# Reordered drain of the pipelined attention and feed-forward kernel: the tail order on the scalar, tensor and vector engines, and the wait-absorbing pad

A Trainium2 kernel in raw Bass, reviewed for correctness before it was run.

## The reference

~~~python
import numpy as np
import jax
import jax.numpy as jnp
def _softmax(x, axis=-1):
    return jax.nn.softmax(x, axis=axis)
def _gelu(x):
    return jax.nn.gelu(x, approximate=True)
def _silu(x):
    return jax.nn.silu(x)
def _sigmoid(x):
    return jax.nn.sigmoid(x)
def _layernorm(x, axis=-1, eps=1e-05):
    m = jnp.mean(x, axis=axis, keepdims=True)
    v = jnp.var(x, axis=axis, keepdims=True)
    return (x - m) / jnp.sqrt(v + eps)
def _scatter_add(tgt, idx, src, axis=0):
    return tgt.at[idx].add(src)
def _segment_sum(src, seg, n):
    return jax.ops.segment_sum(src, seg, n)
kernel_name = 'mk_flamingo_gated_d1_seqx_r8_dba243'
def setup_inputs(seed: int=0):
    np.random.seed(seed)
    _w = jnp.asarray
    def _rec_inputs():
        import jax
        import jax.numpy as jnp
        _rk = jax.random.key(seed)
        x = -0.0003929 + 0.9999 * jax.random.normal(jax.random.fold_in(_rk, 1), (4, 256, 256), jnp.float32)
        _lenS = 256 - jax.random.randint(jax.random.fold_in(_rk, 7), (4,), 0, max(1, 256 // 4) + 1, jnp.int32)
        _lenS2 = 256 - jax.random.randint(jax.random.fold_in(_rk, 8), (4,), 0, max(1, 256 // 4) + 1, jnp.int32)
        _ctx_2048P = jax.random.normal(jax.random.fold_in(_rk, 11), (4, 16, 256), jnp.float32)
        _ctx_2048c = jax.random.dirichlet(jax.random.fold_in(_rk, 511), 0.3 * jnp.ones((16,), jnp.float32), (4, 256))
        _ctx_2048t = jnp.einsum('bsk,bkd->bsd', _ctx_2048c, _ctx_2048P)
        _ctx_2048t = _ctx_2048t * jax.lax.rsqrt(jnp.mean(jnp.square(_ctx_2048t)) + 1e-12) * 0.953939
        ctx_2048 = -1.39393e-06 + 0.999914 * (_ctx_2048t + 0.3 * jax.random.normal(jax.random.fold_in(_rk, 611), (4, 256, 256), jnp.float32))
        itok_BxS_0_1023 = jax.random.randint(jax.random.fold_in(_rk, 12), (4, 256), 0, 128, jnp.int32)
        _g = jax.random.normal(jax.random.fold_in(_rk, 9001), (2, 1), jnp.float32)
        _g = jnp.sign(_g) * jnp.maximum(jnp.abs(_g), 1.0) + (_g == 0) * 1.0
        g_xattn = _g[0]
        g_ffn = _g[1]
        return (x, ctx_2048, itok_BxS_0_1023, g_xattn, g_ffn)
    x, ctx_2048, itok_BxS_0_1023, g_xattn, g_ffn = _rec_inputs()
    def _L0_xattn_setup():
        import jax, jax.numpy as jnp
        import numpy as np
        B, Lq, Lk = (2, 512, 128)
        Q_DIM, KV_DIM = (256, 256)
        H, HD = (16, 128)
        KVC, QC, R = (64, 96, 64)
        LOOKBACK = 8
        NEG = -1e+30
        def _rope(x, L):
            half = x.shape[-1] // 2
            inv_freq = 1.0 / 10000.0 ** (jnp.arange(half, dtype=jnp.float32) / half)
            ang = jnp.arange(L, dtype=jnp.float32)[:, None] * inv_freq
            cos, sin = (jnp.cos(ang), jnp.sin(ang))
            x1, x2 = (x[..., :half], x[..., half:])
            return jnp.concatenate([x1 * cos - x2 * sin, x1 * sin + x2 * cos], axis=-1)
        key = jax.random.key(seed)
        ks = jax.random.split(key, 11)
        def w(k, shape, fan_in):
            return jax.random.normal(k, shape, jnp.float32) / np.sqrt(fan_in).astype(np.float32)
        return {'q': jax.random.normal(ks[0], (B, Lq, Q_DIM), jnp.float32), 'kv': jax.random.normal(ks[1], (B, Lk, KV_DIM), jnp.float32), 'seg_id': jnp.sort(jax.random.randint(ks[2], (B, Lq), 0, Lk), axis=-1), 'W_kvc': w(ks[3], (KV_DIM, KVC), KV_DIM), 'W_dq': w(ks[4], (Q_DIM, QC), Q_DIM), 'W_uq': w(ks[5], (QC, H * HD), QC), 'W_qr': w(ks[6], (QC, H * R), QC), 'W_uk': w(ks[7], (KVC, H * HD), KVC), 'W_kr': w(ks[8], (KVC, R), KVC), 'W_uv': w(ks[9], (KVC, H * HD), KVC), 'W_o': w(ks[10], (H * HD, Q_DIM), H * HD)}
    _L0_xattn_all = _L0_xattn_setup()
    _L0_xattn_in = {k: v for k, v in _L0_xattn_all.items() if k in ('W_kvc', 'W_dq', 'W_uq', 'W_qr', 'W_uk', 'W_kr', 'W_uv', 'W_o')}
    del _L0_xattn_all
    def _L0_ffn_setup():
        import jax, jax.numpy as jnp
        import numpy as np
        EPS = 1e-05
        def rms_norm(x):
            return x * jax.lax.rsqrt(jnp.mean(x * x, axis=-1, keepdims=True) + EPS)
        def act_quant(x):
            scale = 127.0 / jnp.clip(jnp.max(jnp.abs(x), axis=-1, keepdims=True), 1e-05)
            q = jnp.clip(jnp.round(x * scale), -128.0, 127.0) / scale
            return x + jax.lax.stop_gradient(q - x)
        def weight_quant(w):
            scale = 1.0 / jnp.clip(jnp.mean(jnp.abs(w)), 1e-05)
            q = jnp.clip(jnp.round(w * scale), -1.0, 1.0) / scale
            return w + jax.lax.stop_gradient(q - w)
        def bitlinear158(x, w, b):
            xq = act_quant(rms_norm(x))
            wq = weight_quant(w)
            return jnp.einsum('bsd,od->bso', xq, wq) + b
        def layer_norm(x, g, b):
            mu = jnp.mean(x, axis=-1, keepdims=True)
            var = jnp.mean((x - mu) ** 2, axis=-1, keepdims=True)
            return (x - mu) * jax.lax.rsqrt(var + EPS) * g + b
        key = jax.random.key(seed)
        ks = jax.random.split(key, 3)
        d, inner = (256, 1024)
        x = jax.random.normal(ks[0], (4, 256, d), dtype=jnp.float32)
        w1 = jax.random.normal(ks[1], (inner, d), dtype=jnp.float32) * 0.02
        b1 = jnp.zeros((inner,), jnp.float32)
        ln_g = jnp.ones((inner,), jnp.float32)
        ln_b = jnp.zeros((inner,), jnp.float32)
        w2 = jax.random.normal(ks[2], (d, inner), dtype=jnp.float32) * 0.02
        b2 = jnp.zeros((d,), jnp.float32)
        return {'x': x, 'w1': w1, 'b1': b1, 'ln_g': ln_g, 'ln_b': ln_b, 'w2': w2, 'b2': b2}
    _L0_ffn_all = _L0_ffn_setup()
    _L0_ffn_in = {k: v for k, v in _L0_ffn_all.items() if k in ('w1', 'b1', 'ln_g', 'ln_b', 'w2', 'b2')}
    del _L0_ffn_all
    return {'x': x, 'ctx_2048': ctx_2048, 'itok_BxS_0_1023': itok_BxS_0_1023, 'g_xattn': g_xattn, 'g_ffn': g_ffn, 'L0_xattn_W_kvc': _L0_xattn_in['W_kvc'], 'L0_xattn_W_dq': _L0_xattn_in['W_dq'], 'L0_xattn_W_uq': _L0_xattn_in['W_uq'], 'L0_xattn_W_qr': _L0_xattn_in['W_qr'], 'L0_xattn_W_uk': _L0_xattn_in['W_uk'], 'L0_xattn_W_kr': _L0_xattn_in['W_kr'], 'L0_xattn_W_uv': _L0_xattn_in['W_uv'], 'L0_xattn_W_o': _L0_xattn_in['W_o'], 'L0_ffn_w1': _L0_ffn_in['w1'], 'L0_ffn_b1': _L0_ffn_in['b1'], 'L0_ffn_ln_g': _L0_ffn_in['ln_g'], 'L0_ffn_ln_b': _L0_ffn_in['ln_b'], 'L0_ffn_w2': _L0_ffn_in['w2'], 'L0_ffn_b2': _L0_ffn_in['b2']}
def reference(x, ctx_2048, itok_BxS_0_1023, g_xattn, g_ffn, L0_xattn_W_kvc, L0_xattn_W_dq, L0_xattn_W_uq, L0_xattn_W_qr, L0_xattn_W_uk, L0_xattn_W_kr, L0_xattn_W_uv, L0_xattn_W_o, L0_ffn_w1, L0_ffn_b1, L0_ffn_ln_g, L0_ffn_ln_b, L0_ffn_w2, L0_ffn_b2):
    import jax
    import jax.numpy as jnp
    def _L0_xattn_ref(q, kv, seg_id, W_kvc, W_dq, W_uq, W_qr, W_uk, W_kr, W_uv, W_o):
        import jax, jax.numpy as jnp
        import numpy as np
        B, Lq, Lk = (2, 512, 128)
        Q_DIM, KV_DIM = (256, 256)
        H, HD = (16, 128)
        KVC, QC, R = (64, 96, 64)
        LOOKBACK = 8
        NEG = -1e+30
        def _rope(x, L):
            half = x.shape[-1] // 2
            inv_freq = 1.0 / 10000.0 ** (jnp.arange(half, dtype=jnp.float32) / half)
            ang = jnp.arange(L, dtype=jnp.float32)[:, None] * inv_freq
            cos, sin = (jnp.cos(ang), jnp.sin(ang))
            x1, x2 = (x[..., :half], x[..., half:])
            return jnp.concatenate([x1 * cos - x2 * sin, x1 * sin + x2 * cos], axis=-1)
        b, lq, _ = q.shape
        lk = kv.shape[1]
        kv_c = kv @ W_kvc
        q_c = q @ W_dq
        q_nope = (q_c @ W_uq).reshape(b, lq, H, HD).transpose(0, 2, 1, 3)
        q_rope = (q_c @ W_qr).reshape(b, lq, H, R).transpose(0, 2, 1, 3)
        k_nope = (kv_c @ W_uk).reshape(b, lk, H, HD)
        v = (kv_c @ W_uv).reshape(b, lk, H, HD)
        k_rope = kv_c @ W_kr
        q_rope = _rope(q_rope, lq)
        k_rope = _rope(k_rope, lk)
        scale = 1.0 / np.sqrt(HD + R).astype(np.float32)
        scores = (jnp.einsum('bhqd,bkhd->bhqk', q_nope, k_nope) + jnp.einsum('bhqr,bkr->bhqk', q_rope, k_rope)) * scale
        k_ids = jnp.arange(lk)[None, None, :]
        qs = seg_id[:, :, None]
        good = (k_ids <= qs) & (k_ids >= qs - LOOKBACK)
        scores = jnp.where(good[:, None, :, :], scores, NEG)
        attn = jax.nn.softmax(scores, axis=-1)
        out = jnp.einsum('bhqk,bkhd->bqhd', attn, v).reshape(b, lq, H * HD)
        return out @ W_o
    def _L0_ffn_ref(x, w1, b1, ln_g, ln_b, w2, b2):
        import jax, jax.numpy as jnp
        import numpy as np
        EPS = 1e-05
        def rms_norm(x):
            return x * jax.lax.rsqrt(jnp.mean(x * x, axis=-1, keepdims=True) + EPS)
        def act_quant(x):
            scale = 127.0 / jnp.clip(jnp.max(jnp.abs(x), axis=-1, keepdims=True), 1e-05)
            q = jnp.clip(jnp.round(x * scale), -128.0, 127.0) / scale
            return x + jax.lax.stop_gradient(q - x)
        def weight_quant(w):
            scale = 1.0 / jnp.clip(jnp.mean(jnp.abs(w)), 1e-05)
            q = jnp.clip(jnp.round(w * scale), -1.0, 1.0) / scale
            return w + jax.lax.stop_gradient(q - w)
        def bitlinear158(x, w, b):
            xq = act_quant(rms_norm(x))
            wq = weight_quant(w)
            return jnp.einsum('bsd,od->bso', xq, wq) + b
        def layer_norm(x, g, b):
            mu = jnp.mean(x, axis=-1, keepdims=True)
            var = jnp.mean((x - mu) ** 2, axis=-1, keepdims=True)
            return (x - mu) * jax.lax.rsqrt(var + EPS) * g + b
        h = jax.nn.silu(bitlinear158(x, w1, b1))
        h = jax.nn.gelu(h, approximate=False)
        h = layer_norm(h, ln_g, ln_b)
        return bitlinear158(h, w2, b2)
    x = x + jnp.tanh(g_xattn[0]) * _L0_xattn_ref(_layernorm(x, axis=-1), ctx_2048, itok_BxS_0_1023, L0_xattn_W_kvc, L0_xattn_W_dq, L0_xattn_W_uq, L0_xattn_W_qr, L0_xattn_W_uk, L0_xattn_W_kr, L0_xattn_W_uv, L0_xattn_W_o)
    x = x + jnp.tanh(g_ffn[0]) * _L0_ffn_ref(_layernorm(x, axis=-1), L0_ffn_w1, L0_ffn_b1, L0_ffn_ln_g, L0_ffn_ln_b, L0_ffn_w2, L0_ffn_b2)
    return x
_drawn_inputs = setup_inputs
def setup_inputs(seed=0):
    import zlib
    import numpy as np
    out = dict(_drawn_inputs(seed))
    spreads = {'L0_ffn_b1': (0.0, 0.1),
     'L0_ffn_ln_g': (1.0, 0.2),
     'L0_ffn_ln_b': (0.0, 0.1),
     'L0_ffn_b2': (0.0, 0.1)}
    factors = {}
    for name, (base, spread) in spreads.items():
        noise = np.random.default_rng([zlib.crc32(name.encode()), seed]).standard_normal(out[name].shape)
        drawn = base * np.exp(spread * noise) if base else spread * noise
        out[name] = jnp.asarray(drawn.astype(out[name].dtype))
    for name, factor in factors.items():
        out[name] = (out[name] * factor).astype(out[name].dtype)
    return out
~~~

## The kernel before

This version passed the check below.

Parts that the change does not touch are left out, as marked.

~~~python
from contextlib import ExitStack
import numpy as np
import concourse.bass as bass
from concourse import mybir
B, S, D = 4, 256, 256
H, HD, R = 16, 128, 64
KVC, QC = 64, 96
INNER = 1024
LOOKBACK = 8
P = 128
TILES = S // P
DC = D // P
IC = INNER // P
PAIRS = H // 2
GROUP = 4
STEPS = H // GROUP
F = B * TILES
N = F * STEPS
AHEAD = 2
SCALE = float(1.0 / np.sqrt(np.float32(HD + R)))
NEG = -1e30
EPS = 1e-5
MAGIC = 12582912.0
LIFT = 20480.0
QMAX = 127.0
EYE, COS, SIN, CONSTS = 0, P, P + 2 * S, P + 3 * S
REST = B - 1
# ... lines 28 to 42 left out
    half = R // 2
    ctx = rows("ctx_2048", B, TILES, P, DC, P).transpose(4, 1, 3, 0, 2)
    wkr = rows("L0_xattn_W_kr", KVC, R)
    wkr_swap = np.concatenate([wkr[:, half:], wkr[:, :half]], 1)
    wqr = rows("L0_xattn_W_qr", QC, PAIRS, 2, R)
    wqr_swap = np.concatenate([wqr[..., half:], wqr[..., :half]], 3)
    wkvc = rows("L0_xattn_W_kvc", DC, P, KVC).transpose(1, 0, 2)
    wfold = np.concatenate([rows("L0_xattn_W_uq", QC, H, HD).transpose(2, 1, 0),
                            rows("L0_xattn_W_uk", KVC, H, HD).transpose(2, 1, 0)], 2)
    wmo = np.concatenate([rows("L0_xattn_W_uv", KVC, H, HD).transpose(2, 1, 0),
                          rows("L0_xattn_W_o", H, HD, D).transpose(1, 0, 2)], 2)
    gates = np.concatenate([rows("g_xattn", 1), rows("g_ffn", 1)])
    return {
        "x": rows("x", F, P, D).transpose(1, 0, 2),
        "ctx_first": ctx[:, :, :, 0, :],
        "ctx_rest": ctx[:, :, :, 1:, :].reshape(P, TILES, DC, REST * P),
        "seg": rows("itok_BxS_0_1023", F, P).transpose(1, 0),
        "gates": np.broadcast_to(gates, (P, 2)),
        "wdq": rows("L0_xattn_W_dq", DC, P, QC).transpose(1, 0, 2),
        "wkvc": np.concatenate([wkvc, wkvc], 2),
        "wkr": np.stack([np.concatenate([wkr, wkr], 1), np.concatenate([wkr_swap, wkr_swap], 1)], 1),
        "wrope": np.concatenate([wqr.reshape(QC, STEPS, 2 * P), wqr_swap[:, :, ::-1, :].reshape(QC, STEPS, 2 * P)], 2),
        "wfold": wfold,
        "wmo": wmo,
        "w1": rows("L0_ffn_w1", INNER, DC, P).transpose(2, 1, 0),
        "w2": rows("L0_ffn_w2", D, IC, P).transpose(2, 1, 0),
        "b1": rows("L0_ffn_b1", INNER), "ln_g": rows("L0_ffn_ln_g", INNER),
        "ln_b": rows("L0_ffn_ln_b", INNER), "b2": rows("L0_ffn_b2", D),
        "consts": shape_constants(),
    }
def build(nc, src, out):
    fp32, bf16, i16, i32 = mybir.dt.float32, mybir.dt.bfloat16, mybir.dt.int16, mybir.dt.int32
    ALU, ACT, AX = mybir.AluOpType, mybir.ActivationFunctionType, mybir.AxisListType
    KT = S // P
    with ExitStack() as stack:
        def sb(name, shape, dt=fp32):
            return stack.enter_context(nc.sbuf_tensor(name, shape, dt))
        def ps(name, shape, dt=fp32):
            return stack.enter_context(nc.psum_tensor(name, shape, dt))
        def sem(name):
            return stack.enter_context(nc.semaphore(name))
        x_all = sb("x_all", [P, F, D])
        ctx_first = sb("ctx_first", [P, KT, DC, P])
        ctx_rest = sb("ctx_rest", [P, KT, DC, REST * P])
        seg_i = sb("seg_i", [P, F], i32)
        cst = sb("cst", [P, CONSTS])
        wdq = sb("wdq", [P, DC, QC])
        wkvc = sb("wkvc", [P, DC, 2 * KVC])
        wkr = sb("wkr", [KVC, 2, 2 * R])
        wfold = sb("wfold", [HD, H, QC + KVC])
        wmo = sb("wmo", [HD, H, KVC + D])
        w1_sb = sb("w1_sb", [P, DC * INNER])
        w2_sb = sb("w2_sb", [P, IC * D])
        b1_bc = sb("b1_bc", [P, INNER])
        g_bc = sb("g_bc", [P, INNER])
        lb_bc = sb("lb_bc", [P, INNER])
        b2_bc = sb("b2_bc", [P, D])
        gates = sb("gates", [P, 2])
        wrope = sb("wrope", [QC, STEPS, 4 * P])
        wcat = sb("wcat", [QC, PAIRS, 2, P])
        m_sb = sb("m_sb", [P, PAIRS, D])
        w1T = sb("w1T", [P, DC, INNER], bf16)
        w2T = sb("w2T", [P, IC, D], bf16)
        eye_b = sb("eye_b", [P, P], bf16)
        ones = sb("ones", [P, P])
        half_neg = sb("half_neg", [P, F])
        half = sb("half", [P, 1])
        eps = sb("eps", [P, F])
        pad = sb("pad", [P, 2])
        iota = sb("iota", [P, S])
        mask = sb("mask", [P, KT, F, P], bf16)
        seg_f = sb("seg_f", [P, F])
        neg_seg = sb("neg_seg", [P, F])
        far = sb("far", [P, F])
        farthest = sb("farthest", [P, 2])
        wide = sb("wide", [1, 1], i32)
        tgate = sb("tgate", [P, 2])
        wabs = sb("wabs", [P, 2])
        wmean = sb("wmean", [P, 2])
        winv = sb("winv", [P, 2])
        wdeq = sb("wdeq", [P, 2])
        prob_room = sb("prob_room", [P, 2 * GROUP * KT * P])
        probT_room = sb("probT_room", [P, 2 * KT * GROUP * P])
        xn = sb("xn", [P, TILES, D])
        xnT = sb("xnT", [P, DC, S])
        a_stats = sb("a_stats", [P, F, 6])
        a_mv = sb("a_mv", [P, F, 2])
        a_var = sb("a_var", [P, F])
        a_root = sb("a_root", [P, F])
        qcT = sb("qcT", [QC, B * S])
        kcat = sb("kcat", [P, B, 2, S])
        kvc1 = sb("kvc1", [P, KT, B, KVC])
        key_turned_room = sb("key_turned_room", [P, REST, P])
        qcat = sb("qcat", [P, STEPS, 2, 2, P])
        turned = sb("turned", [P, 2, S])
        prob_narrow = prob_room[:, :].rearrange("p (n h s) -> p n h s", n=2 * KT, h=GROUP)
        prob_wide = prob_room[:, :].rearrange("p (n h s) -> p n h s", n=2, h=GROUP)
        probT = probT_room[:, :].rearrange("p (n t h s) -> p n t h s", n=2, t=KT, h=GROUP)
        neg_max = sb("neg_max", [P, 2, GROUP])
        esum = sb("esum", [P, 2, GROUP])
        rsum = sb("rsum", [P, 2, GROUP])
        latT = sb("latT", [P, PAIRS, P])
        x_stats = sb("x_stats", [P, 6])
        x_mv = sb("x_mv", [P, 2])
        x_small = sb("x_small", [P, 9])
        xl = sb("xl", [P, D])
        xqT = sb("xqT", [P, DC, P], bf16)
        z = sb("z", [P, 2, INNER])
        h_stats = sb("h_stats", [P, 12])
        h_mv = sb("h_mv", [P, 2])
        h_small = sb("h_small", [P, 9])
        h = sb("h", [P, 2, INNER])
        hqT = sb("hqT", [P, IC, P], bf16)
        junk = sb("junk", [P, INNER], bf16)
        y = sb("y", [P, D])
        VAR, RSTD, SQ, MS, RRMS, AMAX, YMAX, FLOOR, QMUL = range(9)
        halves = [slice(i * INNER // 2, (i + 1) * INNER // 2) for i in range(2)]
        x_deq = sb("x_deq", [P, 1])
        h_deq = sb("h_deq", [P, 1])
        def xs(i):
            return x_small[:, i:i + 1]
        def hs(i):
            return h_small[:, i:i + 1]
        bank_pair = ps("bank_pair", [P, 512])
        bank_swap = ps("bank_swap", [P, 512])
        bank_score = ps("bank_score", [P, 2, 512])
        bank_prob = ps("bank_prob", [P, 512])
        bank_lat = ps("bank_lat", [P, 512])
        bank_ff = ps("bank_ff", [P, 2, 512])
        in_sems = {n: sem("in_" + n) for n in (
            "eye", "rope", "x0", "x1", "x2", "x3", "ctx_first0", "ctx_first1", "ctx_rest0", "ctx_rest1", "seg", "gates", "wdq", "wkvc",
            "wkr", "wrope0", "wrope1", "wrope2", "wrope3", "wfold0", "wfold1", "wfold2", "wfold3", "wmo0", "wmo1", "wmo2", "wmo3",
            "w1", "w2", "b1", "ln_g", "ln_b", "b2")}
        out_stored = sem("out_stored")
        consts_made = sem("consts_made")
        mask_made = sem("mask_made")
        far_ready = sem("far_ready")
# ... lines 180 to 470 left out
        def _(act):
# ... lines 472 to 546 left out
            def sum_squares(c):
                act.wait_ge(h_ready, c + 1)
                nc.scalar.activation(junk[:, :], h[:, slot(c), :], ACT.Square, scale=float(INNER) ** -0.5,
                                     accum_out=hs(SQ)).then_inc(h_sumsq, 1)
            def copy_h(c):
                act.wait_ge(hqT_ready, c + 1)
                if c > 0:
                    act.wait_ge(down_ready, c)
                nc.scalar.activation(hqT[:, :, :], turned_bank(c).bitcast(i16).rearrange("p (c s) -> p c s", c=IC),
                                     ACT.Copy, bias=-LIFT).then_inc(hqT_copied, 1)
            def copy_latT(f, k):
                act.wait_ge(lat_ready, step_no(f, k) + 1)
                if f > 0:
                    act.wait_ge(attn_ready, f)
                nc.scalar.copy(latT[:, 2 * k:2 * k + 2, :],
                               bank_lat[:, 0:2 * P].rearrange("p (j s) -> p j s", j=2)).then_inc(latT_copied, 1)
            def copy_probT(f, k, kts):
                n = step_no(f, k)
                if n >= 2:
                    act.wait_ge(lat_ready, n - 1)
                for kt in range(kts):
                    act.wait_ge(probT_ready, n * kts + kt + 1)
                    nc.scalar.copy(probT[:, k % 2, kt, :, :],
                                   bank_prob[:, :].rearrange("p (h s) -> p h s", h=GROUP)).then_inc(probT_copied, 1)
            def exponentials(f, k, kts):
                n = step_no(f, k)
                src = score_banks(k, kts)
                act.wait_ge(max_done, n + 1)
                if n >= prob_slots(kts):
                    act.wait_ge(probT_ready, (n - prob_slots(kts) + 1) * kts)
                if n >= 2:
                    act.wait_ge(rsum_done, n - 1)
                for j in range(GROUP):
                    last = nc.scalar.activation(prob_of(n, kts)[:, j, :], src[:, j, :], ACT.Exp,
                                                bias=neg_max[:, k % 2, j:j + 1], accum_out=esum[:, k % 2, j:j + 1])
                last.then_inc(exp_done, 1)
            def main(kts):
                lag = turn_lag(kts)
                for kt in range(1, kts):
                    square_dists(kt)
                for item in range(1, 2 * kts):
                    copy_latents(item, kts)
                    copy_keys(item, kts)
                def body(f):
                    for k in range(STEPS):
                        if step_no(f, k) >= lag + 1:
                            copy_latT(*behind(f, k, lag + 1))
                        if step_no(f, k) >= lag:
                            copy_probT(*behind(f, k, lag), kts)
                        if k == 1 and there(f, 2):
                            gelu(f - 2)
                        if k == 2 and there(f, 3):
                            copy_h(f - 3)
                        if 2 <= step_no(f, k) < B + 1:
                            copy_x(step_no(f, k) - 1)
                        if k == 3 and there(f, 1):
                            copy_x1(f - 1)
                        exponentials(f, k, kts)
                        prepare(f, k)
                        if k == 2 and there(f, 1):
                            centre_x(f - 1)
                        if k == 0 and there(f, 2):
                            tanh(f - 2)
                        if k == 3 and there(f, 2):
                            sum_squares(f - 2)
                def after():
                    copy_latT(F - 1, STEPS - 1 - lag)
                    for k in range(STEPS - lag, STEPS):
                        copy_probT(F - 1, k, kts)
                        copy_latT(F - 1, k)
                        if k == STEPS - lag:
                            tanh(F - 2)
                    copy_h(F - 3)
                    gelu(F - 2)
                    centre_x(F - 1)
                    copy_x1(F - 1)
                    sum_squares(F - 2)
                    tanh(F - 1)
                    gelu(F - 1)
                    copy_h(F - 2)
                    sum_squares(F - 1)
                    copy_h(F - 1)
                run_tiles(body, after)
            choose(act, main)
        @block.tensor
        def _(pe):
            pe.wait_ge(in_sems["eye"], 16)
            def transpose_inputs(b):
                pe.wait_ge(xn_ready, b + 1)
                if b >= 1:
                    pe.wait_ge(qc_copied, b)
                for t in range(TILES):
                    for c in range(DC):
                        last = nc.tensor.transpose(bank_ff[:, 1, c * S + t * P:c * S + (t + 1) * P],
                                                   xn[:, t, c * P:(c + 1) * P], eye)
                last.then_inc(xT_ready, 1)
            def queries(b):
                if b == 0:
                    pe.wait_ge(in_sems["wdq"], 16)
                pe.wait_ge(xT_copied, b + 1)
                for c in range(DC):
                    last = nc.tensor.matmul(bank_ff[0:QC, 1, 0:S], wdq[:, c, :], xnT[:, c, :], start=(c == 0), stop=(c == DC - 1))
                last.then_inc(qc_ready, 1)
            def latents(item, kts):
                lo, hi = key_batches(item, kts)
                kt, n = item % kts, (hi - lo) * P
                ctx = ctx_first if lo == 0 else ctx_rest
                if item == 0:
                    pe.wait_ge(in_sems["wkvc"], 16)
                else:
                    pe.wait_ge(kvk_copied, item)
                pe.wait_ge(in_sems[f"ctx_{'first' if lo == 0 else 'rest'}{kt}"], 16)
                for c in range(DC):
                    last = nc.tensor.matmul(bank_ff[:, 0, 0:n], wkvc[:, c, :], ctx[:, kt, c, :], start=(c == 0), stop=(c == DC - 1))
                last.then_inc(kvc_ready, 1)
            def keys(item, kts):
                lo, hi = key_batches(item, kts)
                kt, n = item % kts, (hi - lo) * P
                at = slice(kt * P, (kt + 1) * P)
                if item == 0:
                    pe.wait_ge(in_sems["wkr"], 16)
                else:
                    pe.wait_ge(keys_turned, item)
                pe.wait_ge(kvc_copied, item + 1)
                for i in range(2):
                    last = nc.tensor.matmul(bank_score[:, i, 0:n], wkr[:, i, :], kcat[0:KVC, lo:hi, 0, at], start=True, stop=True)
                last.then_inc(keys_ready, 1)
                for b in range(lo, hi):
                    last = nc.tensor.transpose(bank_ff[:, 0, (b - lo) * KVC:(b - lo + 1) * KVC], kcat[0:KVC, b, 0, at], eye[0:KVC, 0:KVC])
                last.then_inc(kvk_ready, 1)
            def fold(i):
                pe.wait_ge(in_sems[f"wfold{i}"], 16)
                if i >= 2:
                    pe.wait_ge(fold_copied, i - 1)
                for j in range(GROUP):
                    last = nc.tensor.matmul(fold_bank(i)[0:QC, j * KVC:(j + 1) * KVC], wfold[:, GROUP * i + j, 0:QC],
                                            wfold[:, GROUP * i + j, QC:QC + KVC], start=True, stop=True)
                last.then_inc(fold_ready, 1)
            def project(f, k):
                s = step_no(f, k)
                if f == 0:
                    pe.wait_ge(fold_copied, k + 1)
                    pe.wait_ge(rope_placed, k + 1)
                if s > 0:
# ... lines 691 to 804 left out
            def transpose_h(c):
                pe.wait_ge(hq_ready, c + 1)
                if c < F - 3:
                    pe.wait_ge(silu_done, 2 * c + 4)
                elif c == F - 3:
                    pe.wait_ge(pair_turned, N)
                elif c == F - 2:
                    pe.wait_ge(y_done, F - 2)
                dst, low = turned_bank(c).bitcast(bf16), low_words(h[:, slot(c), :])
                for j in range(IC):
                    last = nc.tensor.transpose(dst[:, j * P:(j + 1) * P], low[:, j * P:(j + 1) * P], eye_b[:, :])
                last.then_inc(hqT_ready, 1)
            def down(c):
                pe.wait_ge(hqT_copied, c + 1)
                if c == 0:
                    pe.wait_ge(wq_ready, 2)
                for j in range(IC):
                    last = nc.tensor.matmul(turned_bank(c)[:, 0:D], hqT[:, j, :], w2T[:, j, :], start=(j == 0), stop=(j == IC - 1))
                last.then_inc(down_ready, 1)
            def feed_forward_mid(f, k, lag):
                if k == 1 and there(f, 3):
                    transpose_h(f - 3)
                if k == 2 and there(f, 1) and lag == 2:
                    attn_out(f - 1, range(STEPS - 1, STEPS))
            def feed_forward_end(f, k, lag):
                if k == 1 and there(f, 1):
                    attn_out(f - 1, range(STEPS + 1 - lag))
                if k == 2 and there(f, 3):
                    down(f - 3)
                if k == 3 and there(f, 1):
                    up(f - 1)
            def main(kts):
                lag = turn_lag(kts)
                for item in range(1, 2 * kts):
                    latents(item, kts)
                    if item == 1:
                        project(0, 1)
                    keys(item, kts)
                fold(2)
                fold(3)
                def body(f):
                    for k in range(STEPS):
                        n = step_no(f, k)
                        if n == 0:
                            pe.wait_ge(mask_made, kts)
                            pe.wait_ge(keys_turned, 2 * kts)
                        if n == 1:
                            pe.wait_ge(kvk_copied, 2 * kts)
                        if f < F:
                            scores(f, k, kts)
                        if 2 <= n < B + 1:
                            transpose_inputs(n - 1)
                        if k == 3 and there(f, 1):
                            transpose_x(f - 1)
                        if n >= lag:
                            transpose_probs(*behind(f, k, lag), kts)
                        if n + AHEAD < N:
                            project(*ahead(f, k))
                        feed_forward_mid(f, k, lag)
                        if n >= lag:
                            values(*behind(f, k, lag), kts)
                        feed_forward_end(f, k, lag)
                        prepare_end(f, k)
                def after():
                    for k in range(STEPS - lag, STEPS):
                        transpose_probs(F - 1, k, kts)
                        if k == STEPS - 1:
                            attn_out(F - 1, range(STEPS - lag))
                            transpose_h(F - 3)
                        values(F - 1, k, kts)
                    attn_out(F - 1, range(STEPS - lag, STEPS))
                    down(F - 3)
                    transpose_x(F - 1)
                    up(F - 1)
                    transpose_h(F - 2)
                    down(F - 2)
                    transpose_h(F - 1)
                    down(F - 1)
                run_tiles(body, after)
            choose(pe, main)
        @block.vector
        def _(dve):
            links = {"n": 0}
            def link(ins):
                links["n"] += 1
                ins.then_inc(dve_link, 1)
                dve.wait_ge(dve_link, links["n"])
            nc.vector.memset(half_neg[:, :], -0.5)
            nc.vector.memset(half[:, :], 0.5)
            nc.vector.memset(eps[:, :], EPS)
            nc.vector.memset(ones[:, :], 1.0).then_inc(consts_made, 1)
            mid = (P - 1) / 2
            dve.wait_ge(in_sems["seg"], 16)
            link(nc.vector.tensor_copy(seg_f[:, :], seg_i[:, :]))
            nc.vector.tensor_scalar(neg_seg[:, :], seg_f[:, :], -1.0, None, ALU.mult).then_inc(seg_ready, 1)
            link(nc.vector.tensor_scalar(far[:, :], seg_f[:, :], mid, None, ALU.subtract))
            link(nc.vector.tensor_tensor(far[:, :], far[:, :], far[:, :], ALU.mult))
            nc.vector.tensor_reduce(farthest[:, 0:1], far[:, :], AX.X, ALU.max).then_inc(far_ready, 1)
            def input_moments(b):
                lo, hi = b * TILES, (b + 1) * TILES
                dve.wait_ge(in_sems[f"x{b}"], 16)
                for f in range(lo, hi):
                    last = nc.vector.bn_stats(a_stats[:, f, :], x_all[:, f, :])
                link(last)
                for f in range(lo, hi):
                    last = nc.vector.bn_aggr(a_mv[:, f, :], a_stats[:, f, :])
                link(last)
                nc.vector.tensor_scalar(a_var[:, lo:hi], a_mv[:, lo:hi, 1], EPS, None, ALU.add).then_inc(a_var_ready, 1)
            def input_norm(b):
                dve.wait_ge(a_root_ready, b + 1)
                if b >= 1:
                    dve.wait_ge(xT_ready, b)
                for t in range(TILES):
                    f = b * TILES + t
                    last = nc.vector.tensor_scalar(xn[:, t, :], x_all[:, f, :], a_mv[:, f, 0:1], a_root[:, f:f + 1],
                                                   ALU.subtract, ALU.mult)
                last.then_inc(xn_ready, 1)
            def turn_keys(item, kts):
                lo, hi = key_batches(item, kts)
                shape = [R, hi - lo, P]
                at = slice(item % kts * P, item % kts * P + P)
                straight, crossed = (bank_score[:, i, 0:(hi - lo) * P].rearrange("p (b s) -> p b s", s=P) for i in range(2))
                dve.wait_ge(keys_ready, item + 1)
                nc.vector.tensor_tensor(kcat[KVC:P, lo:hi, 0, at], straight[KVC:P, :, :],
                                        cos_tab[KVC:P, 0:1, at].broadcast_to(shape), ALU.mult)
                nc.vector.tensor_tensor(kcat[0:R, lo:hi, 1, at], straight[0:R, :, :],
                                        cos_tab[0:R, 1:2, at].broadcast_to(shape), ALU.mult)
                if item >= 1:
                    dve.wait_ge(keys_done, item)
                nc.vector.tensor_tensor(key_turned_room[:, 0:hi - lo, :], crossed,
                                        sin_tab[:, at].unsqueeze(1).broadcast_to([P, hi - lo, P]), ALU.mult).then_inc(keys_turned, 1)
            def make_mask(kt):
                dve.wait_ge(dist_ready, kt + 1)
                nc.vector.tensor_scalar(mask[:, kt, :, :], z[:, kt, :].rearrange("p (f s) -> p f s", s=P),
                                        (LOOKBACK / 2) ** 2, NEG, ALU.is_gt, ALU.mult).then_inc(mask_made, 1)
            def copy_fold(i):
                dve.wait_ge(fold_ready, i + 1)
                heads = fold_bank(i)[0:QC, 0:GROUP * KVC].rearrange("k (j e c) -> k j e c", e=2, c=KVC)
                nc.vector.tensor_copy(wcat[:, 2 * i:2 * i + 2, 0, 0:KVC], heads[:, :, 0, :])
                nc.vector.tensor_copy(wcat[:, 2 * i:2 * i + 2, 1, R:P], heads[:, :, 1, :]).then_inc(fold_copied, 1)
            def turn_step(f, k):
# ... lines 946 to 992 left out
                w = (w1_sb, w2_sb)[i]
                link(nc.vector.tensor_scalar(w[:, :], w[:, :], winv[:, i:i + 1], 1.0, ALU.mult, ALU.min))
                nc.vector.tensor_scalar(w[:, :], w[:, :], -1.0, MAGIC, ALU.max, ALU.add).then_inc(w_rounded, 1)
            def absmax(src, small):
                links["n"] += 1
                nc.vector.tensor_reduce(small(AMAX), src, AX.X, ALU.max, apply_absolute_value=True).then_inc(dve_link, 1)
                return links["n"]
            def quantise(src, small, amax, floor, scale, count, ready):
                dve.wait_ge(floor, count)
                dve.wait_ge(dve_link, amax)
                nc.vector.tensor_scalar(small(YMAX), small(AMAX), 1.0 / QMAX, small(FLOOR), ALU.mult, ALU.max).then_inc(scale, 1)
                dve.wait_ge(scale, count)
                link(nc.vector.reciprocal(small(QMUL), small(YMAX)))
                nc.vector.tensor_scalar(src, src, small(QMUL), MAGIC + LIFT, ALU.mult, ALU.add).then_inc(ready, 1)
            def take_wait(i=0):
                nc.vector.memset(pad[:, i:i + 1], 0.0)
            def first_product(c):
                if c == 0:
                    dve.wait_ge(in_sems["b1"], 16)
                dve.wait_ge(x_deq_ready, c + 1)
                dve.wait_ge(up_ready, c + 1)
                for i, part in enumerate(halves):
                    nc.vector.scalar_tensor_tensor(z[:, slot(c), part], bank_ff[:, i, :], x_deq[:, 0:1], b1_bc[:, part],
                                                   ALU.mult, ALU.add).then_inc(z_done, 1)
            def silu(c):
                for i, part in enumerate(halves):
                    dve.wait_ge(tanh_done, 2 * c + i + 1)
                    nc.vector.scalar_tensor_tensor(z[:, slot(c), part], bank_ff[:, i, :], 1.0, z[:, slot(c), part],
                                                   ALU.add, ALU.mult).then_inc(silu_done, 1)
            def moments_h(c):
                for i, part in enumerate(halves):
                    dve.wait_ge(gelu_done, 2 * c + i + 1)
                    take_wait(i)
                    last = nc.vector.bn_stats(h_stats[:, 6 * i:6 * i + 6], z[:, slot(c), part])
                link(last)
                take_wait()
                nc.vector.bn_aggr(h_mv[:, :], h_stats[:, :]).then_inc(h_moments, 1)
            def centre_h(c):
                if c == 0:
                    dve.wait_ge(in_sems["ln_g"], 16)
                dve.wait_ge(h_moments, c + 1)
                nc.vector.scalar_tensor_tensor(h[:, slot(c), :], z[:, slot(c), :], h_mv[:, 0:1], g_bc[:, :],
                                               ALU.subtract, ALU.mult).then_inc(h_centred, 1)
            def scale_h(c):
                if c == 0:
                    dve.wait_ge(in_sems["ln_b"], 16)
                dve.wait_ge(h_rstd, c + 1)
                dve.wait_ge(h_centred, c + 1)
                nc.vector.scalar_tensor_tensor(h[:, slot(c), :], h[:, slot(c), :], hs(RSTD), lb_bc[:, :],
                                               ALU.mult, ALU.add).then_inc(h_ready, 1)
            h_amax, x_amax = {}, {}
            def absmax_h(c):
                dve.wait_ge(h_ready, c + 1)
                h_amax[c] = absmax(h[:, slot(c), :], hs)
            def quantise_h(c):
                quantise(h[:, slot(c), :], hs, h_amax[c], h_floor, h_scale, c + 1, hq_ready)
            def absmax_x(c):
                dve.wait_ge(xl_made, c + 1)
                x_amax[c] = absmax(xl[:, :], xs)
            def quantise_x(c):
                quantise(xl[:, :], xs, x_amax[c], x_floor, x_scale, c + 1, xq_ready)
            def residual(c):
                x1 = x_all[:, c, :]
                if c == 0:
                    dve.wait_ge(gates_done, 1)
                dve.wait_ge(attn_ready, c + 1)
                nc.vector.scalar_tensor_tensor(x1, attn_bank(c), tgate[:, 0:1], x1, ALU.mult, ALU.add).then_inc(x1_done, 1)
                dve.wait_ge(x1_done, c + 1)
                take_wait()
                link(nc.vector.bn_stats(x_stats[:, :], x1))
                take_wait()
                nc.vector.bn_aggr(x_mv[:, :], x_stats[:, :]).then_inc(x_moments, 1)
            def output(c):
                dve.wait_ge(h_deq_ready, c + 1)
                dve.wait_ge(bias_added, c + 1)
                dve.wait_ge(down_ready, c + 1)
                if c > 0:
                    dve.wait_ge(out_stored, 16 * c)
                nc.vector.scalar_tensor_tensor(y[:, :], turned_bank(c)[:, 0:D], h_deq[:, 0:1], x_all[:, c, :],
                                               ALU.mult, ALU.add).then_inc(y_done, 1)
            def feed_forward(f, k):
                if k == 0 and there(f, 2):
                    first_product(f - 2)
                if k == 0 and there(f, 3):
                    quantise_h(f - 3)
                if k == 0 and there(f, 2):
                    silu(f - 2)
                if k == 1 and there(f, 2):
                    moments_h(f - 2)
                    centre_h(f - 2)
                if k == 2 and there(f, 1):
                    residual(f - 1)
                    absmax_x(f - 1)
                    quantise_x(f - 1)
                if k == 3 and there(f, 2):
                    scale_h(f - 2)
                    absmax_h(f - 2)
            def softmax_max(f, k, kts):
                n = step_no(f, k)
                dve.wait_ge(score_ready, n + 1)
                if n >= 2:
                    dve.wait_ge(exp_done, n - 1)
                nc.vector.tensor_reduce(neg_max[:, k % 2, :], score_banks(k, kts), AX.X, ALU.max,
                                        negate=True).then_inc(max_done, 1)
            def invert_sums(f, k):
                n = step_no(f, k)
                dve.wait_ge(exp_done, n + 1)
                if n >= 2:
                    dve.wait_ge(prob_scaled, n - 1)
                nc.vector.reciprocal(rsum[:, k % 2, :], esum[:, k % 2, :]).then_inc(rsum_done, 1)
            so_far = links["n"]
            def main(kts):
                links["n"] = so_far
                for kt in range(1, kts):
                    make_mask(kt)
                copy_fold(1)
                for item in range(1, 2 * kts):
                    if item == 1:
                        turn_step(0, 1)
                    turn_keys(item, kts)
                copy_fold(2)
                copy_fold(3)
                def body(f):
                    for k in range(STEPS):
                        n = step_no(f, k)
                        if k == 3 and there(f, 3):
                            output(f - 3)
                        softmax_max(f, k, kts)
                        if n >= 1:
                            invert_sums(*behind(f, k, 1))
                        if n + AHEAD < N:
                            turn_step(*ahead(f, k))
                        prepare(f, k)
                        feed_forward(f, k)
                def after():
                    invert_sums(F - 1, STEPS - 1)
                    first_product(F - 2)
                    quantise_h(F - 3)
                    silu(F - 2)
                    residual(F - 1)
                    output(F - 3)
                    absmax_x(F - 1)
                    quantise_x(F - 1)
                    moments_h(F - 2)
                    centre_h(F - 2)
                    scale_h(F - 2)
                    first_product(F - 1)
                    absmax_h(F - 2)
                    silu(F - 1)
                    quantise_h(F - 2)
                    moments_h(F - 1)
                    centre_h(F - 1)
                    scale_h(F - 1)
                    absmax_h(F - 1)
                    output(F - 2)
                    quantise_h(F - 1)
                    output(F - 1)
                run_tiles(body, after)
            choose(dve, main)
def kernel(**inputs):
    import numpy as _np
    import concourse.bacc as _bacc
    from concourse import mybir as _mybir
    from concourse.bass_utils import run_bass_kernel_spmd as _run
    nc = _bacc.Bacc("TRN2", target_bir_lowering=False, num_devices=1)
    arrays, src = {}, {}
    for name, a in lay_out(inputs).items():
        arrays[f"in_{name}"] = a = _np.ascontiguousarray(a)
        src[name] = nc.dram_tensor(f"in_{name}", a.shape, _mybir.dt.from_np(a.dtype), kind="ExternalInput").ap()
    out = nc.dram_tensor("out_x", (B, S, D), _mybir.dt.float32, kind="ExternalOutput").ap()
    build(nc, src, out)
    r = _run(nc, [arrays], core_ids=[0])
    return r.results[0]["out_x"]
~~~

## The change

The change shortens the serial tail after the last attention step. It brings forward the chain that feeds the last tile's up-projection: residual, centring, quantising and transposing of x. The transpose, down-projection and output of tile F-3, which are off that chain, move later on each engine. `moments_h(F - 2)` fills the vector engine's time while the scalar engine centres x, and a third pad column keeps the residual's wait-taking memsets apart from those of `moments_h`.

~~~diff
--- before.py
+++ after.py
@@ -107,9 +107,9 @@
         ones = sb("ones", [P, P])
         half_neg = sb("half_neg", [P, F])
         half = sb("half", [P, 1])
         eps = sb("eps", [P, F])
-        pad = sb("pad", [P, 2])
+        pad = sb("pad", [P, 3])
         iota = sb("iota", [P, S])
         mask = sb("mask", [P, KT, F, P], bf16)
         seg_f = sb("seg_f", [P, F])
         neg_seg = sb("neg_seg", [P, F])
@@ -615,11 +615,11 @@
                         copy_probT(F - 1, k, kts)
                         copy_latT(F - 1, k)
                         if k == STEPS - lag:
                             tanh(F - 2)
-                    copy_h(F - 3)
                     gelu(F - 2)
                     centre_x(F - 1)
+                    copy_h(F - 3)
                     copy_x1(F - 1)
                     sum_squares(F - 2)
                     tanh(F - 1)
                     gelu(F - 1)
@@ -869,13 +869,13 @@
                     for k in range(STEPS - lag, STEPS):
                         transpose_probs(F - 1, k, kts)
                         if k == STEPS - 1:
                             attn_out(F - 1, range(STEPS - lag))
-                            transpose_h(F - 3)
                         values(F - 1, k, kts)
                     attn_out(F - 1, range(STEPS - lag, STEPS))
+                    transpose_h(F - 3)
+                    transpose_x(F - 1)
                     down(F - 3)
-                    transpose_x(F - 1)
                     up(F - 1)
                     transpose_h(F - 2)
                     down(F - 2)
                     transpose_h(F - 1)
@@ -1057,11 +1057,11 @@
                     dve.wait_ge(gates_done, 1)
                 dve.wait_ge(attn_ready, c + 1)
                 nc.vector.scalar_tensor_tensor(x1, attn_bank(c), tgate[:, 0:1], x1, ALU.mult, ALU.add).then_inc(x1_done, 1)
                 dve.wait_ge(x1_done, c + 1)
-                take_wait()
+                take_wait(2)
                 link(nc.vector.bn_stats(x_stats[:, :], x1))
-                take_wait()
+                take_wait(2)
                 nc.vector.bn_aggr(x_mv[:, :], x_stats[:, :]).then_inc(x_moments, 1)
             def output(c):
                 dve.wait_ge(h_deq_ready, c + 1)
                 dve.wait_ge(bias_added, c + 1)
@@ -1129,13 +1129,13 @@
                     first_product(F - 2)
                     quantise_h(F - 3)
                     silu(F - 2)
                     residual(F - 1)
-                    output(F - 3)
+                    moments_h(F - 2)
                     absmax_x(F - 1)
                     quantise_x(F - 1)
-                    moments_h(F - 2)
                     centre_h(F - 2)
+                    output(F - 3)
                     scale_h(F - 2)
                     first_product(F - 1)
                     absmax_h(F - 2)
                     silu(F - 1)
~~~

## The check

The check is the build for the chip, then a run in the instruction-level simulator with its race detector on. The run must end, and the outputs must be finite and agree with the reference within bounds. The ways it can end:

A. it passes
B. a data race: two accesses to the same memory (SBUF, PSUM or DRAM) that nothing orders, a PSUM bank conflict among them
C. a semaphore race: a wait that different increments can meet, or an increment or clear that is not ordered with a wait and can change what the wait sees
D. deadlock or hang: instructions wait on each other for ever, whether the build finds the cycle, the simulator stops, or the run times out
E. NaN or inf turns up in an output or on the way
F. wrong values: finite, but they differ from the reference by more than the check allows
G. a read of memory that was never written or still holds another tile's data, or an access out of bounds
H. the build refuses the kernel: no space, an operand or instruction that the hardware rules do not allow, or a check of the builder such as low-precision accumulation
I. the chip stops the program with an error

## The review, before the run

F = 8, N = 32 and STEPS = 4. Only the drain order and `pad` change. The tail handles h-tiles 5 (F-3), 6 and 7, and x-tile 7.

**Deadlock, followed by program order.**
- DVE runs `first_product(6)`, `quantise_h(5)`, `silu(6)` and `residual(7)`, which needs `attn_ready` 8. PE gives that in the second `attn_out`, now ahead of `transpose_h(5)`.
- `moments_h(6)` needs `gelu_done` 14. ACT runs `gelu(6)` straight after the attention copies, behind `silu_done` only.
- `absmax_x(7)` needs `xl_made` 8. `centre_x(7)` follows gelu on ACT and no longer sits behind `copy_h(5)`.
- PE `transpose_h(5)` needs `hq_ready` 6 and `pair_turned` 32. `transpose_x(7)` needs the quantised x, which DVE issues before `output(5)`.
- `down(5)` needs `hqT_copied` 6. `copy_h(5)` needs `hqT_ready` 6 and `down_ready` 5, the latter from `down(4)` in the last body trip.
- `output(5)` needs `down_ready` 6. Nothing before `down(5)` in the visible code needs `y_done` 6; `transpose_h(6)` does and comes later.

No cycle appears. A hidden wait on `y_done` in `transpose_x` would create one. A wait in `up` would not, since `up(7)` follows `down(5)`.

**PSUM.** This part deserves the least trust, because the bodies of `transpose_x`, `up`, `attn_bank` and `turned_bank` are not shown.
- Formerly `copy_h(5)`, `down(5)`, `output(5)`, `quantise_x(7)` and `transpose_x(7)` formed one ordered chain. Now `transpose_x(7)` can overlap ACT's read in `copy_h(5)`, and it precedes `down(5)`. If it wrote `turned_bank(5)`, this would be a race. The Trainium skill's page on PSUM makes overlapping accesses to one bank and quadrant a collision even at different columns.
- The wait on `pair_turned` suggests that tile 5 turns in `bank_pair`. The steady state already has `transpose_x(f-1)` beside `output(f-3)` at k = 3, so those use separate banks there.
- The old tail put `transpose_h(5)` between two parts of `attn_out(7)`, so `attn_bank(7)` is not `turned_bank(5)`. A transpose into the attention bank or `bank_ff` is safe: DVE issues xq after `residual(7)` and `silu(6)`.
- Reads of other banks by ACT's attention copies stay covered: `centre_x(7)` comes after those copies, and `xl_made` reaches PE through xq.
- Reuse by `transpose_h(6)` is held by `pe.wait_ge(y_done, F - 2)`.

**SBUF reuse.**
- `h`: `centre_h(6)` writes the slot of tile 4, freed by `output(4)`. `centre_h(7)` overwrites tile 5's slot and still follows `output(5)`, whose `down_ready` covers the later `transpose_h(5)`.
- `hqT`: guarded by `down_ready` in `copy_h`.
- `h_deq`: tile 6's value needs `quantise_h(6)`'s `h_scale`, still behind `output(5)`.
- `h_mv`, `h_stats`: tile 5's readers finished by `scale_h(5)` in the last body trip.
- `y`: `out_stored` 16*5 is unchanged.

**Same-engine hazards.** The skill's VectorE page says that the pipeline drain does not make an unsynchronised read-after-write safe, so adjacency matters.
- `residual(7)` now abuts `moments_h(6)`. With the old pad, the second residual memset and the first moments memset would both write column 0 with nothing proving the first complete.
- `take_wait(2)` separates them, and `[P, 3]` contains index 2. The two column-2 writes have `link(bn_stats)` between them. Successive residuals are separated through `x_moments` and `xl_made`.
- - Inside `moments_h` the two writes of column 0 are separated by `link(last)`, and across tiles columns 0 and 1 by `h_moments` in `centre_h`.
- `centre_h` waits on `h_moments`; `scale_h` waits on `h_centred`.

**Counts.** No increment is added or removed. `links["n"]` is taken in emission order, so `absmax_x`'s value remains right after the extra link before it.

**GpSimd.** Its hidden tail is unchanged. An earlier `h_moments` can only be consumed late, and `scale_h(6)` still waits on `h_rstd`.

**Space and numerics.** SBUF use is about 196 KB per partition, so four more bytes fit. The arithmetic is untouched.

Chances: A 75%, B 12%, C 2%, D 7%, E 0.5%, F 1.5%, G 1%, H 0.5%, I 0.5%.

Forecast: A

## The result

The version passed the check. It also gave the right result on a Trainium2 chip.

## An earlier try

An earlier version of this change failed with a data race:

~~~text
RaceCondition: Single-core race (core 0)
WRITE(pad) without proper synchronization with prior op WRITE(pad) which is DVE instruction #367, but this WRITE is only synchronized with DVE instructions through #366.
Prior Instruction I-5784 : DVE Memset wait:S[dve_link]>=56 out=[dt.float32@pad_set:[[2, 128], [1, 1]]] mode=Const constant=0 
Current Instruction I-5787 : DVE Memset wait:S[gelu_done]>=13 out=[dt.float32@pad_set:[[2, 128], [1, 1]]] mode=Const constant=0 
~~~

From that version to this one:

~~~diff
--- before.py
+++ after.py
@@ -102,19 +102,19 @@
         wcat = sb("wcat", [QC, PAIRS, 2, P])
         m_sb = sb("m_sb", [P, PAIRS, D])
         w1T = sb("w1T", [P, DC, INNER], bf16)
         w2T = sb("w2T", [P, IC, D], bf16)
         eye_b = sb("eye_b", [P, P], bf16)
         ones = sb("ones", [P, P])
         half_neg = sb("half_neg", [P, F])
         half = sb("half", [P, 1])
         eps = sb("eps", [P, F])
-        pad = sb("pad", [P, 2])
+        pad = sb("pad", [P, 3])
         iota = sb("iota", [P, S])
         mask = sb("mask", [P, KT, F, P], bf16)
         seg_f = sb("seg_f", [P, F])
         neg_seg = sb("neg_seg", [P, F])
         far = sb("far", [P, F])
         farthest = sb("farthest", [P, 2])
         wide = sb("wide", [1, 1], i32)
         tgate = sb("tgate", [P, 2])
         wabs = sb("wabs", [P, 2])
@@ -1052,21 +1052,21 @@
             def quantise_x(c):
                 quantise(xl[:, :], xs, x_amax[c], x_floor, x_scale, c + 1, xq_ready)
             def residual(c):
                 x1 = x_all[:, c, :]
                 if c == 0:
                     dve.wait_ge(gates_done, 1)
                 dve.wait_ge(attn_ready, c + 1)
                 nc.vector.scalar_tensor_tensor(x1, attn_bank(c), tgate[:, 0:1], x1, ALU.mult, ALU.add).then_inc(x1_done, 1)
                 dve.wait_ge(x1_done, c + 1)
-                take_wait()
+                take_wait(2)
                 link(nc.vector.bn_stats(x_stats[:, :], x1))
-                take_wait()
+                take_wait(2)
                 nc.vector.bn_aggr(x_mv[:, :], x_stats[:, :]).then_inc(x_moments, 1)
             def output(c):
                 dve.wait_ge(h_deq_ready, c + 1)
                 dve.wait_ge(bias_added, c + 1)
                 dve.wait_ge(down_ready, c + 1)
                 if c > 0:
                     dve.wait_ge(out_stored, 16 * c)
                 nc.vector.scalar_tensor_tensor(y[:, :], turned_bank(c)[:, 0:D], h_deq[:, 0:1], x_all[:, c, :],
                                                ALU.mult, ALU.add).then_inc(y_done, 1)
~~~

## Which parts matter

Each of these was run through the same check:

- the change without its part at lines 111 to 111 (from `pad = sb("pad", [P, 2])`) of the kernel before: was refused by the build ("IndexError: slice (Some(2), Some(3), None) for dimension 1 is out of range [0, 2] for [128, 2] /   line 1126, in body: feed_forward(f, k) /   line 1084, in feed_forward: residual(f - 1)")
- the change without its part at lines 619 to 622 (from `copy_h(F - 3)`) of the kernel before: passed the check
- the change without its part at lines 1061 to 1063 (from `take_wait()`) of the kernel before: failed with a data race ("RaceCondition: Single-core race (core 0) / WRITE(pad) without proper synchronization with prior op WRITE(pad) which is DVE instruction #367, but this WRITE is only synchronized with DVE instructions through #366. / Prior Instruction I-5784 : DVE Memset wait:S[dve_link]>=56 out=[dt.float32@pad_set:[[3, 128], [1, 1]]] mode=Const constant=0 ")

## Why

**The pad column decides it.** The new vector-engine tail puts `moments_h(F - 2)` directly after `residual(F - 1)`. With F = 8 these are h-tile 6 and x-tile 7.

`residual` ends with a memset that absorbs the wait of `link(nc.vector.bn_stats(x_stats[:, :], x1))`, then `bn_aggr`. `moments_h(6)` opens with `take_wait(0)` behind `dve.wait_ge(gelu_done, 2 * c + i + 1)`, which is 2·6 + 0 + 1 = 13. The earlier try reported exactly this pair: a Memset with `wait:S[dve_link]>=56` and a Memset with `wait:S[gelu_done]>=13`, both on one pad column.

- The wait on `gelu_done` 13 proves nothing about the first memset. That gelu follows `silu(6)`, which the vector engine issues before `residual(7)`.
- The `dve_link` wait carried by the first memset reaches only the `bn_stats` before it. That agrees with "only synchronized with DVE instructions through #366", the memset being #367.
- In the old tail, `absmax_x` and `quantise_x` stood between the two. `dve.wait_ge(dve_link, amax)` in `quantise` waits on a vector instruction later than that memset. The reorder removed this cover.

`take_wait(2)` gives the residual its own column. Its two writes there have the link between them. Successive residuals are separated by the same `quantise` wait.

Two runs with a part left out fit this. With `[P, 3]` but plain `take_wait()`, the same race returned at #367. With `take_wait(2)` but `[P, 2]`, the build refused the slice out of range.

Column 1 would have been a likely second slip: `moments_h` writes column 1 behind `gelu_done` 14, which also proves nothing about the residual. That is not run.

**No deadlock, because the tensor and vector moves agree.**
- Tensor engine, in code order: `transpose_h(5)`, `transpose_x(7)`, `down(5)`, `up(7)`, `transpose_h(6)`.
- Vector engine, in code order: `quantise_h(5)`, `residual(7)`, `moments_h(6)`, `quantise_x(7)`, `centre_h(6)`, `output(5)`.

`transpose_x(7)` needs the quantised x, which the vector engine makes before it reaches `output(5)`. `output(5)` waits for `down_ready` 6 from `down(5)`, which stands after `transpose_x(7)`. Later, `transpose_h(6)` waits for `y_done` 6, and `output(5)` needs nothing that follows it on the tensor engine.

The small slip here is to move only the tensor line. With `output(F - 3)` left before `absmax_x(F - 1)`, the vector engine would stop at `output(5)` waiting for `down(5)`. The tensor engine would stop earlier in its own order, at `transpose_x(7)`, waiting for the x that is quantised after `output(5)`. That is not run.

**The scalar move is not needed for correctness.** The run that keeps `copy_h(F - 3)` in its old place passed. There `copy_h(5)` waits for `transpose_h(5)`, whose `hq_ready` 6 comes from `quantise_h(5)`, ahead of `residual(7)`.

**Reuse of `hqT` and the turned bank.** `copy_h` waits for `down_ready`, so `hqT` is not overwritten under the previous `down`. `transpose_h(6)` is held by `pe.wait_ge(y_done, F - 2)` until `output(5)` has read its bank.

**What stays open.** `transpose_x(7)` now stands before `down(5)`, and no printed wait keeps it from running beside `copy_h(5)`. The clean run with the race detector says they do not clash. The printed lines do not tell which bank `transpose_x` writes, so whether separate banks or a wait keeps them apart is not settled. Nor was the change run without its tensor-engine or its vector-engine reorder alone, and no run gives the time saved.

## On a chip

The simulator checks that accesses are ordered, and does not show how engines overlap in time on silicon; the Trainium skill's page on PSUM says that overlapping accesses of two engines to one bank and quadrant raise an error and can return wrong data. The one chip result reported is right, which does not cover every interleaving. On the chip effect of the earlier try's two unordered zero writes to `pad`, nothing is shown.

## The review in hindsight

The forecast was right. The deciding step was the adjacency check: "With the old pad, the second residual memset and the first moments memset would both write column 0 with nothing proving the first complete." It names the pair that the earlier try's message reports, and the run without `take_wait(2)` brings the same race back. The review then closed the new column as well, with its bounds ("`[P, 3]` contains index 2"), the link between its two writes, and the order across tiles.

The deadlock trace put the engines side by side in program order and found the right dependence: x is quantised "before `output(5)`". Its remark that a wait on `y_done` inside `transpose_x` would close a cycle is sound for `y_done` 6, the count it had just named, since `output(5)` needs `down(5)`, which stands after `transpose_x(7)`.

It put the least trust in the PSUM banks. The clean run shows no conflict there. The review's argument from k = 3 of the steady state reaches h-tiles up to 4; tile 5 turns behind a different wait, on `pair_turned`, so the argument does not settle its bank, and no run isolates it.

## What to carry to other kernels

When stages of a pipeline are reordered on one engine, check every scratch location that both new neighbours write, even one used only to absorb waits: an instruction that used to stand between them may have carried the wait that ordered them. A wait on another engine's semaphore does not order a write that nothing puts before that engine's increment, so ask whether the increment comes after the write in question. The Trainium skill's page on VectorE gives the same warning for reads after writes: issue order on one engine is not a completion guarantee.
